# A change to a kernel

A Trainium2 kernel in raw Bass. Each change is traced through the code before it is run; then its result is given, and at the end why.

## The inputs

From the reference program:

~~~python
kernel_name = 'mk_seq_postln_d1_jaxref_r8_b17c87'
_drawn_inputs = setup_inputs
def setup_inputs(seed: int=0):
    np.random.seed(seed)
    _w = jnp.asarray
    def _L0_attn_setup():
        import jax, jax.numpy as jnp
        import numpy as np
        B, N, D = (8, 128, 512)
        H = 8
        HEAD_DIM = D // H
        E = HEAD_DIM // H
        key = jax.random.key(seed)
        ks = jax.random.split(key, 7)
        s = 0.02
        return {'x': jax.random.normal(ks[0], (B, N, D), dtype=jnp.float32), 'Wqk_w': jax.random.normal(ks[1], (2 * HEAD_DIM, D), dtype=jnp.float32) * s, 'Wqk_b': jnp.zeros((2 * HEAD_DIM,), dtype=jnp.float32), 'Wv_w': jax.random.normal(ks[2], (HEAD_DIM, D), dtype=jnp.float32) * s, 'Wv_b': jnp.zeros((HEAD_DIM,), dtype=jnp.float32), 'Wo_w': jax.random.normal(ks[3], (D, HEAD_DIM), dtype=jnp.float32) * s, 'Wo_b': jnp.zeros((D,), dtype=jnp.float32)}
    _L0_attn_in = _L0_attn_setup()
    def _L0_ffn_setup():
        import jax, jax.numpy as jnp
        import numpy as np
        H = 512
        I = 1792
        G = 128
        def dequant(q, s, g=G):
            O, In = q.shape
            return (q.reshape(O, In // g, g).astype(s.dtype) * s[:, :, None]).reshape(O, In)
        key = jax.random.key(seed)
        ks = jax.random.split(key, 7)
        x = jax.random.normal(ks[0], (2, 256, H), dtype=jnp.float32)
        def mk_qlinear(kq, ksc, out_d, in_d):
            q = jax.random.randint(kq, (out_d, in_d), -8, 8, dtype=jnp.int32)
            s = jax.random.uniform(ksc, (out_d, in_d // G), dtype=jnp.float32, minval=0.005, maxval=0.02)
            return (q, s)
        gate_q, gate_s = mk_qlinear(ks[1], ks[2], I, H)
        up_q, up_s = mk_qlinear(ks[3], ks[4], I, H)
        down_q, down_s = mk_qlinear(ks[5], ks[6], H, I)
        return {'x': x, 'gate_q': gate_q, 'gate_s': gate_s, 'up_q': up_q, 'up_s': up_s, 'down_q': down_q, 'down_s': down_s}
    _L0_ffn_in = _L0_ffn_setup()
    _d = {'L0_attn_x': _L0_attn_in['x'], 'L0_attn_Wqk_w': _L0_attn_in['Wqk_w'], 'L0_attn_Wqk_b': _L0_attn_in['Wqk_b'], 'L0_attn_Wv_w': _L0_attn_in['Wv_w'], 'L0_attn_Wv_b': _L0_attn_in['Wv_b'], 'L0_attn_Wo_w': _L0_attn_in['Wo_w'], 'L0_attn_Wo_b': _L0_attn_in['Wo_b'], 'L0_ffn_gate_q': _L0_ffn_in['gate_q'], 'L0_ffn_gate_s': _L0_ffn_in['gate_s'], 'L0_ffn_up_q': _L0_ffn_in['up_q'], 'L0_ffn_up_s': _L0_ffn_in['up_s'], 'L0_ffn_down_q': _L0_ffn_in['down_q'], 'L0_ffn_down_s': _L0_ffn_in['down_s']}
    _x0 = _d['L0_attn_x']
    _d['L0_attn_x'] = jax.random.normal(jax.random.fold_in(jax.random.key(seed), 1), (2, 1024, 512), dtype=_x0.dtype)
    del _x0
    return _d
def setup_inputs(seed=0):
    import zlib
    import numpy as np
    out = dict(_drawn_inputs(seed))
    spreads = {'L0_attn_Wqk_b': (0.0, 0.8), 'L0_attn_Wv_b': (0.0, 0.8), 'L0_attn_Wo_b': (0.0, 0.1)}
    factors = {'L0_attn_Wqk_w': 8.0, 'L0_attn_Wv_w': 8.0, 'L0_attn_Wo_w': 8.0}
    for name, (base, spread) in spreads.items():
        noise = np.random.default_rng([zlib.crc32(name.encode()), seed]).standard_normal(out[name].shape)
        drawn = base * np.exp(spread * noise) if base else spread * noise
        out[name] = jnp.asarray(drawn.astype(out[name].dtype))
    for name, factor in factors.items():
        out[name] = (out[name] * factor).astype(out[name].dtype)
    return out
~~~

## The kernel

This version passes the check below. Parts that the changes do not touch are left out, as marked.

~~~python
from contextlib import ExitStack
import numpy as np
import concourse.bass as bass
from concourse import mybir
ALU = mybir.AluOpType
ACT = mybir.ActivationFunctionType
F32 = mybir.dt.float32
F16 = mybir.dt.float16
I32 = mybir.dt.int32
AX = mybir.AxisListType
P = 128
B, N, D = 2, 1024, 512
T = B * N
H, E = 8, 8
HD = H * E
I = 1792
C = D // P
G = I // P
TB = 512
# ... lines 20 to 26 stand in the diff
PARTS = 4 * (1 + N // TB)
VC = 32
HG = 4
NG = H // HG
STEPS = NG * KT
# ... lines 32 to 38 stand in the diff
HELD = 4
# ... lines 40 to 46 stand in the diff
            return ctx.enter_context(nc.sbuf_tensor(name, shape, dt))
        def sem(name):
            return ctx.enter_context(nc.semaphore(name))
        stack = [sb(f"stack{b}", [P, 2 * TH * N], F16) for b in range(B)]
        qs = [stack[b][:, 0:TH * N].rearrange("p (k t n) -> p k t n", k=N // TB, t=TH) for b in range(B)]
        ks = [stack[b][:, TH * N:].rearrange("p (t n) -> p t n", t=TH) for b in range(B)]
# ... lines 53 to 61 left out
        gamma = sb("gamma", [P, B], F32)
        arena = sb("arena", [P, NB, C * TB], F32)
        xt = [arena[:, k, :].rearrange("p (c n) -> p c n", c=C) for k in range(2)]
        vst = [arena[:, 2 + b, :].rearrange("p (k h v) -> p k h v", k=KT, h=H) for b in range(B)]
        x1t = [arena[:, k, :].bitcast(F16).rearrange("p (t m n) -> p t m n", t=BT, n=P) for k in range(NB)]
        x1v = [arena[:, k, :].bitcast(F16).rearrange("p (t s c n) -> p s c t n", t=BT, s=2, c=C) for k in range(NB)]
        x1 = sb("x1", [P, T // P, D], F32)
# ... lines 69 to 71 left out
        wg = sb("wg", [P, C, I], F16)
        wu = sb("wu", [P, C, I], F16)
        pbuf = sb("pbuf", [P, 4, 2 * TB], F32)
        sg = [pbuf[:, 0, k * TB:(k + 1) * TB] for k in range(2)]
        wob = sb("wob", [P, BT, D], F32)
# ... lines 77 to 83 stand in the diff
        gs_s, us_s = [scales[:, k * G * C:(k + 1) * G * C].rearrange("p (g c) -> p g c", g=G) for k in range(2)]
        ds_s = scales[:, 2 * G * C:].rearrange("p (c g) -> p c g", c=C)
        small = sb("small", [P, 3 * G * C], F32)
        ratio = sb("ratio", [P, 3 * G * C], F32)
        gr, ur = [ratio[:, k * G * C:(k + 1) * G * C].rearrange("p (g c) -> p g c", g=G) for k in range(2)]
        dr = ratio[:, 2 * G * C:].rearrange("p (c g) -> p c g", c=C)
        ident = sb("ident", [P, P], F32)
        mhalf = sb("mhalf", [P, BT], F32)
# ... lines 92 to 99 stand in the diff
        mres = sb("mres", [P, HG * BT], F32)
        mp = sb("mp", [P, 2, 3 * HG * BT], F16)
        mrows = sb("mrows", [3 * HG * BT, 2, P], F16)
        ident16 = sb("ident16", [P, P], F16)
# ... lines 104 to 107 left out
        ps = ctx.enter_context(nc.psum_tensor("ps", [P, 8, TB], F32))
        bank = [ps[:, k, :] for k in range(8)]
        AVB = 6
        VTB = (3, AVB)
        gbank, ubank = (bank[4], bank[7]), (bank[5], bank[6])
        RING = (4, 5, 7)
        s_xt = [[sem(f"xt_loaded{k}_{c}") for c in range(C)] for k in range(2)]
        s_wqk = sem("qk_weights_loaded")
# ... lines 116 to 121 stand in the diff
        s_dq = sem("down_q_loaded")
        s_id = sem("identity_ready")
        s_fill = sem("stack1_filled")
        s_pick = sem("pick_columns_ready")
        s_zero = sem("v_zeroed")
# ... lines 127 to 140 left out
        s_low = sem("qk_low_ready")
        s_put = sem("rows_placed_in_psum")
# ... lines 143 to 149 stand in the diff
        s_mld = [sem(f"max_rows_in_stack{g}") for g in range(NG)]
        s_scf = sem("scores_full")
        s_exp = sem("exp_done")
        s_av = sem("av_step_done")
        s_ave = sem("av_evacuated")
        s_rec = sem("denominators_inverted")
        s_add = sem("attention_added")
# ... lines 157 to 163 left out
        s_x1t = [sem(f"x1t_turned{u}") for u in range(NB)]
# ... lines 165 to 174 left out
        s_tf = sem("results_turned")
        s_tr = sem("results_added")
# ... lines 177 to 221 stand in the diff
            return slice(part, part + 3, 2) if kind == 0 else slice(2 * part, 2 * part + 2)
        def place_rows(engine, jj):
            for kind in range(2):
                for part in range(2):
                    for slot in range(4)[half_slots(kind, part)]:
                        r, at = ROWS * jj + E * slot, kind * HD + jj * HD // 2
                        src = (high, low)[part][at:at + HD // 2, :]
                        if kind:
                            engine.dma_start(ks[1][r:r + E, :, :], src).then_inc(s_stk1[jj], 16)
# ... lines 231 to 234 left out
        def first_unit(n):
            u, r = divmod(n, H * BT * 2)
            g, r = divmod(r, FG)
            tt, r = divmod(r, BT * 4)
            qt, r = divmod(r, 4)
            half, jj = divmod(r, 2)
# ... lines 241 to 249 stand in the diff
                    blk = t // G - 1
                    turns[blk] = p
                    slots[p] = [[], [("turn", blk, 0)], [("turn", blk, 1)], [("turn", blk, 2), ("turn", blk, 3)]]
                elif t < TILES and t + LAG <= p:
# ... lines 254 to 258 left out
        slots, turns = slots_of_periods()
# ... lines 260 to 265 left out
        def _(sp):
            def load_xt(b):
                for k in range(2):
                    if b == 0 and k == 0:
                        sp.dma_start(wqk_s[:], wqkT).then_inc(s_wqk, 16)
                    for c in range(C):
                        q0 = (2 * b + k) * TB
                        sp.dma_start(xt[k][:, c, :], xT[c, :, q0:q0 + TB]).then_inc(s_xt[k][c], 16)
                    if b == 0 and k == 0:
                        sp.dma_start(bqk_s[:], bqk).then_inc(s_bqk, 16)
            load_xt(0)
            sp.dma_start(wv_s[:], wvT).then_inc(s_wv, 16)
            sp.dma_start(bv_s[:], bv).then_inc(s_wv, 16)
# ... lines 279 to 288 stand in the diff
                    sp.dma_start(qs[b][r:r + 3, k, 2 * g:2 * g + 2, :],
                                 mrows[6 * BT * jj:6 * BT * (jj + 1), f % 2, :]).then_inc(s_mld[g], 16)
            max_rows(0)
            sp.dma_start(gs_s[:], gs).then_inc(s_sc, 16)
            sp.dma_start(us_s[:], us).then_inc(s_sc, 16)
            sp.dma_start(ds_s[:], ds).then_inc(s_sc, 16)
            sp.dma_start(x1[:, 0:8, :], x[0:8].rearrange("t p n -> p t n")).then_inc(s_x[0], 16)
            sp.wait_ge(s_low, 3)
# ... lines 297 to 313 stand in the diff
                max_rows(f)
                if f == 5:
                    turn_x1(0)
            for u in range(1, NB):
                turn_x1(u)
            for blk in range(NB - 1):
                sp.wait_ge(s_res, BT * (blk + 1))
                sp.dma_start(out[blk * BT:(blk + 1) * BT].rearrange("t p n -> p t n"),
                             x1[:, blk * BT:(blk + 1) * BT, :]).then_inc(s_out, 16)
            for t in range(T // P - BT, T // P):
                sp.wait_ge(s_res, t + 1)
                sp.dma_start(out[t], x1[:, t, :]).then_inc(s_out, 16)
            sp.wait_ge(s_out, 16 * (NB - 1 + BT))
        @block.gpsimd
        def _(pool):
# ... lines 329 to 389 left out
            def x1_parts(u, t):
# ... lines 391 to 394 left out
                nc.gpsimd.tensor_copy(split[:, t, 0, :], x1[:, n, :]).then_inc(s_hi, 1)
# ... lines 396 to 398 left out
            def apply(n, done, tiles=range(BT)):
                pool.wait_ge(s_rstd, n + 1)
                for t in tiles:
                    x1_t = x1[:, (n % NB) * BT + t, :]
                    nc.gpsimd.tensor_scalar(x1_t, x1_t, mv[:, t, 0:1], rstd[:, t:t + 1], ALU.subtract, ALU.mult)\
# ... lines 404 to 415 stand in the diff
                        add_attention(u, t)
                if f == 4:
# ... lines 418 to 447 left out
        def _(act):
# ... lines 449 to 462 left out
            def high_parts(b):
# ... lines 464 to 466 left out
                for k in range(2):
                    cols = slice(k * TB, (k + 1) * TB)
                    if b:
# ... lines 470 to 472 left out
                        nc.scalar.activation(high[:, cols], qkf[:, cols], ACT.Copy).then_inc(s_high, 1)
# ... lines 474 to 476 left out
            def keep(n):
                kind, k, t = placed[n]
                act.wait_ge(s_put, n + 1)
                if kind:
                    nc.scalar.activation(ks[0][:, t, k * TB:(k + 1) * TB], bank[PUT[n % 3]], ACT.Identity,
# ... lines 482 to 516 stand in the diff
                    wo_out(u, k)
                if kind == "M":
                    max_out(u)
# ... lines 520 to 526 left out
                keep(n)
            project_v(0)
# ... lines 529 to 546 stand in the diff
                  .then_inc(s_gs[t % 2], 1)
            def silu(t):
# ... lines 549 to 553 left out
            def down_out(t, c):
                blk, i = divmod(t, G)
                act.wait_ge(s_df[c], t + 1)
                if i < G - 1:
                    dst, scl = bank[c], dr[:, c, i:i + 1]
                else:
                    dst, scl = y[:, blk % 2, c, :], ds_s[:, c, i:i + 1]
                    if blk >= 2:
                        act.wait_ge(s_tf, BT * (blk - 1))
# ... lines 563 to 570 stand in the diff
                if p < TILES:
                    scale_gate(p, 0)
# ... lines 573 to 583 left out
        def _(pe):
            def projections(b):
                def qk(k, c):
# ... lines 587 to 590 left out
                    mm = nc.tensor.matmul(bank[k], wqk_s[:, c, :], xt[k][:, c, :], start=(c == 0), stop=(c == C - 1))
                    if c == C - 1:
                        mm.then_inc(s_proj, 1)
                def v(c):
                    for k in range(2):
                        mm = nc.tensor.matmul(bank[2][k * HD:(k + 1) * HD, :], wv_s[:, c, :], xt[k][:, c, :],
# ... lines 597 to 621 left out
            def put(n):
                kind, k, t = placed[n]
# ... lines 624 to 629 left out
                for part in range(2):
                    mm = nc.tensor.matmul(bank[PUT[n % 3]], pick[:, kind, part, t, :],
                                          (high, low)[part][:, k * TB:(k + 1) * TB], start=(part == 0), stop=(part == 1))
                mm.then_inc(s_put, 1)
            def first_pass(n):
                u, g, tt, qt, half, jj = first_unit(n)
                b, k = divmod(u, N // TB)
                t = 2 * g + tt
                if b == 0 and qt == 0 and jj == 0:
                    pe.wait_ge(s_kept, 3 * t + 2 + half if k == 0 else 3 * TH + t + 1)
                elif n == 2 * H * BT * 2:
# ... lines 641 to 677 stand in the diff
                b, k = divmod(u, N // TB)
# ... lines 679 to 686 stand in the diff
                    pe.wait_ge(s_projr, 6)
# ... lines 688 to 697 stand in the diff
                pe.wait_ge(s_exp, 2 * n + 2)
                if n == 0:
# ... lines 700 to 709 stand in the diff
            pe.wait_ge(s_still, 1)
            for _ in range(10):
                nc.tensor.matmul(bank[7], still[:, 0:P], still[:], start=True, stop=True)
# ... lines 713 to 724 left out
            for n, use in enumerate(before):
                ring_use(*use)
# ... lines 727 to 743 stand in the diff
                    pe.wait_ge(s_gs[t % 2], C * (t // 2) + c)
                for a in range(2):
                    mm = nc.tensor.matmul(gbank[t % 2], wg[:, c, i * P:(i + 1) * P], x1v[blk][:, a, c, :, :],
                                          start=(c == 0 and a == 0), stop=(a == 1), skip_group_check=True)
                mm.then_inc(s_gf[t % 2], 1)
            def up(t, c):
                blk, i = divmod(t, G)
                if t >= 2 or c:
                    pe.wait_ge(s_us[t % 2], C * (t // 2) + c)
                elif t == 1:
                    pe.wait_ge(s_ave, NB * NG)
                for a in range(2):
                    mm = nc.tensor.matmul(ubank[t % 2], wu[:, c, i * P:(i + 1) * P], x1v[blk][:, a, c, :, :],
                                          start=(c == 0 and a == 0), stop=(a == 1), skip_group_check=True)
                mm.then_inc(s_uf[t % 2], 1)
            def down(t, c):
                blk, i = divmod(t, G)
                if c == 0:
# ... lines 762 to 768 stand in the diff
                    pe.wait_ge(s_tr, BT * (blk - 1) + c + 1)
                for a in range(2):
# ... lines 771 to 777 stand in the diff
                    mm = nc.tensor.transpose(bank[k][:, c * P:(c + 1) * P], y[:, blk % 2, c, k * P:(k + 1) * P],
                                             ident[:])
# ... lines 780 to 793 stand in the diff
                for k, (group, c) in enumerate(((gate, 0), (up, 0), (gate, 1), (up, 1))):
                    if p < TILES:
# ... lines 796 to 798 left out
                    slot(p, k)
        @block.vector
# ... lines 801 to 810 stand in the diff
                for k in range(2):
                    dve.wait_ge(s_projr, 3 * b + k + 1)
                    nc.vector.tensor_reduce(tops[:, k:k + 1], qkf[:, k * TB:(k + 1) * TB], AX.X, ALU.max,
# ... lines 814 to 816 left out
            def scale_row(b):
                dve.wait_ge(s_turned, b + 1)
                src = bank[3][0:1, 0:P].rearrange("p (a n) -> p a n", a=2)
                nc.vector.tensor_reduce(row[:, 0:2], src, AX.X, ALU.max).then_inc(s_row, 1)
# ... lines 821 to 829 left out
            def place_scales(b):
# ... lines 831 to 834 left out
                nc.vector.tensor_copy(gamma[:, b:b + 1], bank[3][:, P + 2:P + 3]).then_inc(s_unit, 1)
            def low_parts():
                dve.wait_ge(s_unit, 3)
                for k in range(2):
                    cols = slice(k * TB, (k + 1) * TB)
                    dve.wait_ge(s_high, k + 1)
                    nc.vector.scalar_tensor_tensor(out=low[:, cols], in0=qkf[:, cols], scalar=unit[:, 0:1],
                                                   in1=high[:, cols], op0=ALU.mult, op1=ALU.subtract).then_inc(s_low, 1)
            def place_v(b):
                dve.wait_ge(s_vt, b + 1)
                for k in range(2):
                    src = bank[VTB[b]].rearrange("p (t k h e) -> p t k h e", t=BT, k=2, h=H)[:, :, k, :, :]
                    nc.vector.tensor_copy(vst[b][:, k * BT:(k + 1) * BT, :, 0:E], src).then_inc(s_vc, 1)
# ... lines 848 to 871 stand in the diff
            def mean_variance(n):
                dve.wait_ge(s_bn, BT * (n + 1))
                if n > NB:
                    dve.wait_ge(s_res, BT * (n - NB))
# ... lines 876 to 886 left out
            def scale_ratios():
# ... lines 888 to 890 left out
                nc.vector.tensor_scalar(small[:], small[:], TINY * TINY / 4, TINY, ALU.is_lt, ALU.mult).then_inc(s_raw, 1)
                dve.wait_ge(s_raw, 2)
                nc.vector.tensor_tensor(scales[:], small[:], scales[:], ALU.add).then_inc(s_raw, 1)
# ... lines 894 to 896 left out
                for first, last, n in ((0, 2 * G * C, C), (2 * G * C, 3 * G * C, G)):
                    own, after, to = [tile[:, first:last].rearrange("p (a n) -> p a n", n=n)
                                      for tile in (scales, small, ratio)]
                    nc.vector.tensor_tensor(to[:, :, 0:n - 1], own[:, :, 0:n - 1], after[:, :, 1:n], ALU.mult)\
                      .then_inc(s_ratio, 1)
            row_maxima(0)
# ... lines 903 to 917 stand in the diff
                    row_maxima(1)
                if n == 38:
                    scale_row(1)
# ... lines 921 to 928 stand in the diff
                    for k in range(2):
# ... lines 930 to 936 stand in the diff
                if t == 0 and c == 0:
                    dve.wait_ge(s_ratio, 2)
                nc.vector.tensor_scalar(ubank[t % 2], ubank[t % 2], ur[:, t % G, c:c + 1], None, ALU.mult)\
                  .then_inc(s_us[t % 2], 1)
            def product(t):
                dve.wait_ge(s_uf[t % 2], C * (t // 2 + 1))
                dve.wait_ge(s_gs[t % 2], C * (t // 2 + 1))
                nc.vector.scalar_tensor_tensor(out=sg[t % 2], in0=ubank[t % 2], scalar=us_s[:, t % G, C - 1:C],
                                               in1=sg[t % 2], op0=ALU.mult, op1=ALU.mult).then_inc(s_us[t % 2], 1)
            def down_out(t, c):
                blk, i = divmod(t, G)
                dve.wait_ge(s_df[c], t + 1)
                if i < G - 1:
                    dst, scl = bank[c], dr[:, c, i:i + 1]
                else:
                    dst, scl = y[:, blk % 2, c, :], ds_s[:, c, i:i + 1]
                    if blk >= 2:
                        dve.wait_ge(s_tf, BT * (blk - 1))
                nc.vector.tensor_scalar(dst, bank[c], scl, None, ALU.mult).then_inc(s_dr[c], 1)
            def add_result(blk, k):
                n = BT * blk + k
                dve.wait_ge(s_tf, n + 1)
                nc.vector.tensor_tensor(x1[:, n, :], bank[k], x1[:, n, :], ALU.add).then_inc(s_tr, 1)
            def result_stats(blk, k):
                n = BT * blk + k
                dve.wait_ge(s_tr, n + 1)
# ... lines 963 to 970 stand in the diff
                        add_result(*args)
            for p in range(PERIODS):
# ... lines 973 to 1005 left out
            for k in range(BT):
                x1_t = x1[:, (NB - 1) * BT + k, :]
                dve.wait_ge(s_rstd, 2 * NB + k)
                nc.vector.tensor_scalar(x1_t, x1_t, mv[:, k, 0:1], rstd[:, k:k + 1], ALU.subtract, ALU.mult)\
                  .then_inc(s_res, 1)
def kernel(L0_attn_x, L0_attn_Wqk_w, L0_attn_Wqk_b, L0_attn_Wv_w, L0_attn_Wv_b, L0_attn_Wo_w, L0_attn_Wo_b,
# ... lines 1012 to 1014 left out
    x = np.asarray(L0_attn_x).reshape(T, D)
    wqk, bqk = np.asarray(L0_attn_Wqk_w), np.asarray(L0_attn_Wqk_b)
# ... lines 1017 to 1025 stand in the diff
        "wqkT": wqk.T.reshape(C, P, 2 * HD).transpose(1, 0, 2),
# ... lines 1027 to 1033 stand in the diff
        "us": np.asarray(L0_ffn_up_s).reshape(G, P, C).transpose(1, 0, 2),
        "dq": np.asarray(L0_ffn_down_q).T.reshape(G, P, D),
        "ds": np.asarray(L0_ffn_down_s).reshape(C, P, G).transpose(1, 0, 2),
# ... lines 1037 to 1039 left out
    args = [nc.dram_tensor(name, a.shape, mybir.dt.from_np(a.dtype), kind="ExternalInput").ap()
# ... lines 1041 to 1045 left out
~~~

## The check

Each version is built for the chip and then run in the instruction-level simulator with its race detector on. The run must end, and the outputs must be finite and agree with the reference within bounds. A version can fail by a data race, a semaphore race, a deadlock, NaN or inf, wrong values, a read of memory that it has not written, or a refusal by the build. The simulator fills memory that was never written with NaN and refuses most reads of bytes that still belong to an earlier tile.

## Change 1, to the kernel above

~~~diff
--- before.py
+++ after.py
@@ -20,7 +20,6 @@
 NB = T // TB
 BT = TB // P
 KT = N // P
-KR = 96
 TH = H // 2
 ROWS = P // 2
 MROW = 4 * E
@@ -32,7 +31,7 @@
 ALL = NB * STEPS
 FG = HG * BT * 2
 FIRST = NB * NG * FG
-AHEAD = FG + 12
+AHEAD = FG + 14
 TILES = NB * G
 LAG = 3
 NM = 6
@@ -40,7 +39,7 @@
 TINY = 2.0 ** -62
 EPS = 1e-5
 MINUS_ONES = float(np.array([0xBC00BC00], np.uint32).view(np.float32)[0])
-def build(nc, x, xT, wqkT, bqk, wvT, bv, woT, gq, gs, uq, us, dq, ds, out):
+def build(nc, x, xT, wqkT, bqk, wvT, bv, woT, bo, gq, gs, uq, us, dq, ds, out):
     ctx = ExitStack()
     with ctx:
         def sb(name, shape, dt):
@@ -77,7 +76,7 @@
         split = sb("split", [P, BT, 2, D], F16)
         wqk_s = sb("wqk_s", [P, C, 2 * HD], F32)
         wv_s = sb("wv_s", [P, C, HD], F32)
-        wo_s = sb("wo_s", [KR, D], F32)
+        wo_s = sb("wo_s", [2 * HD, D], F32)
         bqk_s = sb("bqk_s", [P, 1], F32)
         bv_s = sb("bv_s", [P, 1], F32)
         scales = sb("scales", [P, 3 * G * C], F32)
@@ -92,8 +91,8 @@
         warm = sb("warm", [P, 1], F32)
         still = sb("still", [P, TB], F16)
         avt = sb("avt", [P, 2, TB], F32)
-        att = sb("att", [P, BT, KR], F32)
-        attT = sb("attT", [KR, TB], F32)
+        att = sb("att", [P, BT, HD], F32)
+        attT = sb("attT", [2 * HD, TB // 2], F32)
         rec = sb("rec", [P, BT, HG], F32)
         mxh = sb("mxh", [P, 2, HG * BT, 2], F32)
         mx = sb("mx", [P, 2, HG * BT], F32)
@@ -116,6 +115,8 @@
         s_bqk = sem("qk_bias_loaded")
         s_wv = sem("v_weights_loaded")
         s_wo = sem("out_weights_loaded")
+        s_bo = sem("out_bias_loaded")
+        s_xb = sem("bias_added_to_x")
         s_x = [sem(f"x_loaded{b}") for b in range(B)]
         s_gu = sem("gate_up_loaded")
         s_sc = sem("ffn_scales_loaded")
@@ -143,7 +144,11 @@
         s_kept = sem("rows_kept_in_stack0")
         s_stk1 = [sem(f"rows_in_stack1_half{jj}") for jj in range(2)]
         s_rf = sem("ring_full")
-        s_rr = {"dve": sem("ring_read_by_dve"), "act": sem("ring_read_by_act")}
+        s_rr = sem("first_pass_reduced")
+        s_m0 = sem("first_max_turn_read")
+        s_of = sem("turn_full")
+        s_read = sem("turn_read_by_act")
+        s_norm = sem("attention_normalised")
         s_mxc = sem("maxima_combined")
         s_msp = sem("maxima_split")
         s_mrow = sem("max_parts_ready")
@@ -177,45 +182,59 @@
         s_res = sem("result_ready")
         s_out = sem("output_stored")
         block = ctx.enter_context(nc.Block())
-        def ring_at(n):
-            first = [("first", AHEAD + 4 * n + j, 0) for j in range(4) if AHEAD + 4 * n + j < FIRST]
-            other = []
+        def firsts_at(n, pair):
+            m = AHEAD + 4 * n + 2 * pair
+            return range(m, min(m + 2, FIRST))
+        before = [("first", n) for n in range(AHEAD)]
+        before.insert(FG + 6, ("M", 0))
+        ring_order = before + [("first", n) for n in range(AHEAD, FIRST)]
+        ring_index = {use: i for i, use in enumerate(ring_order)}
+        def ring_bank(*use):
+            return bank[RING[ring_index[use] % 3]]
+        def ring_count(*use):
+            return ring_index[use] + 1
+        def wait_ring_read(engine, kind, n):
+            if kind == "first":
+                engine.wait_ge(s_rr, n + 1)
+            else:
+                engine.wait_ge(s_m0, 1)
+        def turns_at(n, pair):
+            if pair == 0:
+                return []
             f, r = divmod(n + 3, KT)
             if r == 0 and f < NB * NG:
-                other.append(("M", f, 0))
+                return [("M", f, 0)]
             f, r = divmod(n - 9, KT)
-            if r == 0 and 0 <= f:
-                other.append(("avT", f, 0))
+            if r == 0 and f >= 0:
+                return [("avT", f, 0)]
             u, r = divmod(n - STEPS, STEPS)
-            if 0 <= u < NB - 1:
-                if r == 2:
-                    other.append(("attT", u, 0))
-                if r in WO_AT:
-                    other.append(("wo", u, WO_AT.index(r)))
-            return first + other
-        WO_AT = (4, 6, 7, 8)
-        before = [("first", n, 0) for n in range(AHEAD)]
-        before.insert(FG + 4, ("M", 0, 0))
-        tail = [("avT", NB * NG - 1, 0), ("attT", NB - 1, 0)] + [("wo", NB - 1, k) for k in range(BT)]
-        ring_order = before + [use for n in range(ALL) for use in ring_at(n)]
-        BEFORE_TAIL = len(ring_order)
-        ring_order = ring_order + tail
-        ring_index = {use: i for i, use in enumerate(ring_order)}
-        def ring_bank(*use):
-            i = ring_index[use]
-            return bank[RING[i % 3] if i < BEFORE_TAIL else (i - BEFORE_TAIL) % C]
-        def ring_count(*use):
-            return ring_index[use] + 1
-        def reader(use):
-            return "act" if use[0] in ("attT", "wo", "M") else "dve"
-        read_counts = []
-        for i, use in enumerate(ring_order):
-            read_counts.append(1 + sum(reader(other) == reader(use) for other in ring_order[:i]))
-        def wait_read(engine, *use):
-            engine.wait_ge(s_rr[reader(use)], read_counts[ring_index[use]])
-        def wait_ring_read(engine, end):
-            for name in ("dve", "act"):
-                engine.wait_ge(s_rr[name], sum(reader(use) == name for use in ring_order[:end]))
+            if 0 <= u < NB - 1 and r == 2:
+                return [("attT", u, 0)]
+            if 0 <= u < NB - 1 and r in WO_AT:
+                return [("wo", u, WO_AT.index(r))]
+            return []
+        WO_AT = (3, 4)
+        tail = [("avT", NB * NG - 1, 0), ("attT", NB - 1, 0), ("wo", NB - 1, 0), ("wo", NB - 1, 1)]
+        def in_shared_banks():
+            order = []
+            for n in range(ALL):
+                for pair in range(2):
+                    order += [("scores", n, pair)] + turns_at(n, pair)
+            return order + tail
+        shared = in_shared_banks()
+        shared_index = {use: i for i, use in enumerate(shared)}
+        all_turns = [use for use in shared if use[0] != "scores"]
+        turn_count = {use: i + 1 for i, use in enumerate(all_turns)}
+        out_count = {use: i + 1 for i, use in enumerate(use for use in all_turns if use[0] != "avT")}
+        def shared_banks(*use):
+            return 2 * (shared_index[use] % 2)
+        def wait_shared_read(engine, kind, n, k):
+            if kind == "scores":
+                engine.wait_ge(s_exp, 2 * n + k + 1)
+            elif kind == "avT":
+                engine.wait_ge(s_norm, n + 1)
+            else:
+                engine.wait_ge(s_read, out_count[kind, n, k])
         placed = [use for t in range(TH) for use in ((1, 0, t), (0, 0, t), (1, 1, t))] + [(0, 1, t) for t in range(TH)]
         PUT = (0, 1, AVB)
         def half_slots(kind, part):
@@ -241,9 +260,9 @@
             return u, g, tt, qt, half, jj
         def slots_of_periods():
             slots, turns, t = {}, {}, 0
-            ring = {0: [[tail[0]], [], [tail[1]], []], 1: [[use] for use in tail[2:6]]}
+            last = {0: [[], [tail[0]], [], [tail[1]]], 1: [[], [tail[2]], [], [tail[3]]]}
             for p in range(2 * TILES):
-                slots[p] = [[("ring", *use) for use in uses] for uses in ring.get(p, [[]] * C)]
+                slots[p] = [[("tail", *use) for use in uses] for uses in last.get(p, [[]] * C)]
                 if p < HELD or len(turns) == NB:
                     continue
                 if t and t % G == 0 and t // G - 1 not in turns:
@@ -279,10 +298,14 @@
             sp.wait_ge(s_proj, 3)
             load_xt(1)
             sp.dma_start(wo_s[:], woT).then_inc(s_wo, 16)
+            sp.dma_start(wob[:, 0, :], bo).then_inc(s_bo, 16)
             def max_rows(f):
                 u, g = divmod(f, NG)
-                sp.wait_ge(s_rr["act"], read_counts[ring_index["M", f, 0]])
-                sp.wait_ge(s_rf, ring_count("first", (f + 1) * FG - 1, 0))
+                if f:
+                    sp.wait_ge(s_read, out_count["M", f, 0])
+                else:
+                    sp.wait_ge(s_m0, 1)
+                sp.wait_ge(s_rf, ring_count("first", (f + 1) * FG - 1))
                 b, k = divmod(u, N // TB)
                 for jj in range(2):
                     r = ROWS * jj + MROW
@@ -297,17 +320,17 @@
             sp.wait_ge(s_fill, 6)
             place_rows(sp, 1)
             max_rows(1)
-            max_rows(2)
-            max_rows(3)
             for jj in range(2):
                 sp.wait_ge(s_stk1[jj], 16 * PARTS)
             sp.wait_ge(s_vt, B)
             sp.dma_start(x1[:, 8:16, :], x[8:16].rearrange("t p n -> p t n")).then_inc(s_x[1], 16)
+            max_rows(2)
+            max_rows(3)
             def turn_x1(u):
                 for t in range(BT):
                     sp.wait_ge(s_lo, BT * u + t + 1)
                     if u >= 2 and t == 0:
-                        sp.wait_ge(s_av, (u - 1) * 2 * STEPS)
+                        sp.wait_ge(s_av, 2 * (u - 1) * 2 * STEPS)
                     sp.dma_start_transpose(x1t[u][:, t, :, :], split[:, t, :, :].rearrange("p s d -> p (s d)"))\
                         .then_inc(s_x1t[u], 16)
             for f in range(4, NB * NG):
@@ -404,12 +427,19 @@
                       .then_inc(done, 1)
             def add_attention(u, t):
                 n = BT * u + t
-                if t == 0:
-                    pool.wait_ge(s_x[u * TB // N], 16)
-                wait_read(pool, "wo", u, t)
+                pool.wait_ge(s_xb, u * TB // N + 1)
+                pool.wait_ge(s_read, out_count["wo", u, t // 2])
                 nc.gpsimd.tensor_tensor(x1[:, n, :], wob[:, t, :], x1[:, n, :], ALU.add).then_inc(s_add, 1)
+            def add_bias(b):
+                pool.wait_ge(s_bo, 16)
+                pool.wait_ge(s_x[b], 16)
+                half = x1[:, b * N // P:(b + 1) * N // P, :]
+                nc.gpsimd.tensor_tensor(half, half, wob[:, 0:1, :].to_broadcast([P, N // P, D]), ALU.add)\
+                  .then_inc(s_xb, 1)
             for f in range(1, NB * NG):
                 split_max(f)
+                if f <= B:
+                    add_bias(f - 1)
                 u, odd = divmod(f - 3, 2)
                 if f >= 3 and odd == 0:
                     for t in range(BT):
@@ -482,35 +512,40 @@
                                          bias=kbias[:]).then_inc(s_kept, 1)
                 else:
                     nc.scalar.activation(qs[0][:, k, t, :], bank[PUT[n % 3]], ACT.Copy).then_inc(s_kept, 1)
-            def exps(n):
-                for pair in range(2):
-                    pi = 2 * n + pair
-                    act.wait_ge(s_scf, pi + 1)
-                    if n >= 2:
-                        act.wait_ge(s_av, n - 1)
-                    nc.scalar.activation(pbuf[:, pi % 4, :].rearrange("p (a n) -> p a n", a=2),
-                                         ps[:, 2 * (pi % 2):2 * (pi % 2) + 2, :], ACT.Exp,
-                                         scale=gamma[:, n // (ALL // B):n // (ALL // B) + 1]).then_inc(s_exp, 1)
+            def exps(n, pair):
+                pi, at = 2 * n + pair, shared_banks("scores", n, pair)
+                act.wait_ge(s_scf, pi + 1)
+                if n >= 2 and pair == 0:
+                    act.wait_ge(s_av, 2 * (n - 1))
+                nc.scalar.activation(pbuf[:, pi % 4, :].rearrange("p (a n) -> p a n", a=2), ps[:, at:at + 2, :], ACT.Exp,
+                                     scale=gamma[:, n // (ALL // B):n // (ALL // B) + 1]).then_inc(s_exp, 1)
             def av_out(f):
-                act.wait_ge(s_av, (f + 1) * KT)
+                act.wait_ge(s_av, 2 * (f + 1) * KT)
                 if f >= 2:
-                    act.wait_ge(s_rf, ring_count("avT", f - 2, 0))
+                    act.wait_ge(s_of, turn_count["avT", f - 2, 0])
                 nc.scalar.activation(avt[:, f % 2, :], bank[AVB], ACT.Copy).then_inc(s_ave, 1)
+            def first_max_out():
+                act.wait_ge(s_rf, ring_count("M", 0))
+                nc.scalar.activation(mrows[:, 0, :], ring_bank("M", 0)[0:3 * HG * BT, :].bitcast(F16)[:, 0:P],
+                                     ACT.Copy).then_inc(s_m0, 1)
             def max_out(f):
-                act.wait_ge(s_rf, ring_count("M", f, 0))
+                act.wait_ge(s_of, turn_count["M", f, 0])
                 if f >= 2:
                     act.wait_ge(s_mld[f % NG], 16 * 2 * (f // NG))
-                nc.scalar.activation(mrows[:, f % 2, :], ring_bank("M", f, 0)[0:3 * HG * BT, :].bitcast(F16)[:, 0:P],
-                                     ACT.Copy).then_inc(s_rr["act"], 1)
-            def wo_out(u, t):
-                act.wait_ge(s_rf, ring_count("wo", u, t))
+                src = bank[shared_banks("M", f, 0)][0:3 * HG * BT, :].bitcast(F16)[:, 0:P]
+                nc.scalar.activation(mrows[:, f % 2, :], src, ACT.Copy).then_inc(s_read, 1)
+            def wo_out(u, k):
+                act.wait_ge(s_of, turn_count["wo", u, k])
                 if u:
-                    act.wait_ge(s_add, BT * (u - 1) + t + 1)
-                nc.scalar.activation(wob[:, t, :], ring_bank("wo", u, t), ACT.Copy).then_inc(s_rr["act"], 1)
+                    act.wait_ge(s_add, BT * (u - 1) + 2 * k + 2)
+                elif k == 0:
+                    act.wait_ge(s_xb, B)
+                at = shared_banks("wo", u, k)
+                nc.scalar.activation(wob[:, 2 * k:2 * k + 2, :], ps[:, at:at + 2, :], ACT.Copy).then_inc(s_read, 1)
             def att_out(u):
-                act.wait_ge(s_rf, ring_count("attT", u, 0))
-                nc.scalar.activation(attT[:], ring_bank("attT", u, 0)[0:KR, :], ACT.Copy).then_inc(s_rr["act"], 1)
-            def ring_use(kind, u, k):
+                act.wait_ge(s_of, turn_count["attT", u, 0])
+                nc.scalar.activation(attT[:], bank[shared_banks("attT", u, 0)][:, 0:TB // 2], ACT.Copy).then_inc(s_read, 1)
+            def turn_out(kind, u, k):
                 if kind == "attT":
                     att_out(u)
                 if kind == "wo":
@@ -529,18 +564,19 @@
             for n in range(3, len(placed)):
                 keep(n)
             project_qk(1)
-            max_out(0)
+            first_max_out()
             project_v(1)
             high_parts(1)
             for n in range(ALL):
-                exps(n)
-                if n and n % KT == 0:
-                    av_out(n // KT - 1)
-                for use in ring_at(n):
-                    ring_use(*use)
+                for pair in range(2):
+                    exps(n, pair)
+                    if pair and n and n % KT == 0:
+                        av_out(n // KT - 1)
+                    for use in turns_at(n, pair):
+                        turn_out(*use)
             av_out(NB * NG - 1)
             act.wait_ge(s_ratio, 2)
-            act.wait_ge(s_av, ALL)
+            act.wait_ge(s_av, 2 * ALL)
             def scale_gate(t, c):
                 act.wait_ge(s_gf[t % 2], C * (t // 2) + c + 1)
                 nc.scalar.activation(gbank[t % 2], gbank[t % 2], ACT.Copy, scale=gr[:, t % G, c:c + 1])\
@@ -563,8 +599,8 @@
                 nc.scalar.activation(dst, bank[c], ACT.Copy, scale=scl).then_inc(s_dr[c], 1)
             def slot(p, k):
                 for what, *args in slots[p][k]:
-                    if what == "ring":
-                        ring_use(*args)
+                    if what == "tail":
+                        turn_out(*args)
                     if what == "down" and down_by_act(args[1]):
                         down_out(*args)
             for p in range(PERIODS):
@@ -641,37 +677,44 @@
                     for half1 in s_stk1:
                         pe.wait_ge(half1, 16 * PARTS)
                 rows = slice(ROWS * jj, ROWS * (jj + 1))
-                nc.tensor.matmul(ring_bank("first", n, 0), qs[b][rows, k, t, qt * P:(qt + 1) * P],
+                nc.tensor.matmul(ring_bank("first", n), qs[b][rows, k, t, qt * P:(qt + 1) * P],
                                  ks[b][rows, t, half * TB:(half + 1) * TB], start=True, stop=True).then_inc(s_rf, 1)
-            def ring_use(kind, u, k):
-                i = ring_index[kind, u, k]
-                if 3 <= i < BEFORE_TAIL:
-                    wait_read(pe, *ring_order[i - 3])
-                if (kind, u, k) == tail[0]:
-                    pe.wait_ge(s_exp, 2 * ALL)
-                if i >= BEFORE_TAIL + C:
-                    wait_read(pe, *ring_order[i - C])
-                dst = ring_bank(kind, u, k)
+            def turn_maxima(f, dst):
+                pe.wait_ge(s_mrow, f + 1)
+                return nc.tensor.transpose(dst[0:3 * HG * BT, :].bitcast(F16)[:, 0:P], mp[:, f % 2, :], ident16[:])
+            def ring_use(kind, n):
+                i = ring_index[kind, n]
+                if i >= 3:
+                    wait_ring_read(pe, *ring_order[i - 3])
                 if kind == "first":
-                    first_pass(u)
-                    return
+                    first_pass(n)
+                else:
+                    turn_maxima(0, ring_bank("M", 0)).then_inc(s_rf, 1)
+            def turn(kind, u, k):
+                i = shared_index[kind, u, k]
+                wait_shared_read(pe, *shared[i - 2])
+                at = shared_banks(kind, u, k)
+                dst = bank[at]
                 if kind == "M":
-                    pe.wait_ge(s_mrow, u + 1)
-                    mm = nc.tensor.transpose(dst[0:3 * HG * BT, :].bitcast(F16)[:, 0:P], mp[:, u % 2, :], ident16[:])
+                    mm = turn_maxima(u, dst)
                 elif kind == "avT":
                     pe.wait_ge(s_ave, u + 1)
                     for t in range(BT):
                         mm = nc.tensor.transpose(dst[:, t * P:(t + 1) * P], avt[:, u % 2, t * P:(t + 1) * P], ident[:])
                 elif kind == "attT":
-                    wait_read(pe, "avT", NG * u + 1, 0)
-                    for t in range(BT):
-                        mm = nc.tensor.transpose(dst[0:KR, t * P:(t + 1) * P], att[:, t, :], ident[:])
+                    pe.wait_ge(s_norm, NG * (u + 1))
+                    for t in range(0, BT, 2):
+                        mm = nc.tensor.transpose(dst[:, t * HD:(t + 2) * HD],
+                                                 att[:, t:t + 2, :].rearrange("p t n -> p (t n)"), ident[:])
                 else:
                     if k == 0:
                         pe.wait_ge(s_wo, 16)
-                        wait_read(pe, "attT", u, 0)
-                    mm = nc.tensor.matmul(dst, attT[:, k * P:(k + 1) * P], wo_s[:], start=True, stop=True)
-                mm.then_inc(s_rf, 1)
+                        pe.wait_ge(s_read, out_count["attT", u, 0])
+                    for j in range(2):
+                        rows = slice(j * HD, (j + 1) * HD)
+                        mm = nc.tensor.matmul(bank[at + j], attT[rows, k * P:(k + 1) * P], wo_s[rows, :],
+                                              start=True, stop=True)
+                mm.then_inc(s_of, 1)
             def scores(n, pair):
                 u, s = divmod(n, STEPS)
                 g, kt = divmod(s, KT)
@@ -679,8 +722,9 @@
                 pi = 2 * n + pair
                 if kt == 0 and pair == 0:
                     pe.wait_ge(s_mld[g], 16 * 2 * (u + 1))
+                at = shared_banks("scores", n, pair)
                 if pi >= 2:
-                    pe.wait_ge(s_exp, pi - 1)
+                    wait_shared_read(pe, *shared[shared_index["scores", n, pair] - 2])
                 elif pi == 0:
                     pe.wait_ge(s_projr, 5)
                 else:
@@ -688,10 +732,10 @@
                     pe.wait_ge(s_unit, 6)
                 for j in range(2):
                     rows, t = slice(ROWS * j, ROWS * (j + 1)), 2 * g + pair
-                    mm = nc.tensor.matmul(bank[2 * (pi % 2) + j], ks[b][rows, t, kt * P:(kt + 1) * P],
+                    mm = nc.tensor.matmul(bank[at + j], ks[b][rows, t, kt * P:(kt + 1) * P],
                                           qs[b][rows, k, t, :], start=True, stop=True)
                 mm.then_inc(s_scf, 1)
-            def av(n):
+            def av(n, half):
                 u, s = divmod(n, STEPS)
                 g, kt = divmod(s, KT)
                 b = u * TB // N
@@ -700,10 +744,11 @@
                     pe.wait_ge(s_vc, 2 * B)
                 if kt == 0 and n:
                     pe.wait_ge(s_ave, n // KT)
+                lo, hi = half * TB // 2, (half + 1) * TB // 2
                 for j in range(HG):
-                    mm = nc.tensor.matmul(bank[AVB][j * VC:(j + 1) * VC, :], vst[b][:, kt, g * HG + j, :],
-                                          pbuf[:, (2 * n + j // 2) % 4, (j % 2) * TB:(j % 2 + 1) * TB],
-                                          start=(kt == 0), stop=(kt == KT - 1))
+                    mm = nc.tensor.matmul(bank[AVB][j * VC:(j + 1) * VC, lo:hi], vst[b][:, kt, g * HG + j, :],
+                                          pbuf[:, (2 * n + j // 2) % 4, (j % 2) * TB + lo:(j % 2) * TB + hi],
+                                          start=(kt == 0 and half == 0), stop=(kt == KT - 1), skip_group_check=True)
                 mm.then_inc(s_av, 1)
             def piece(p):
                 p[0](*p[1:])
@@ -727,17 +772,16 @@
                 if later and (n < closely or n % 2):
                     piece(later.pop(0))
             for n in range(ALL):
-                uses = ring_at(n)
-                early = 2 if uses and uses[0][0] == "first" else 0
-                scores(n, 0)
-                for use in uses[0:early]:
-                    ring_use(*use)
-                scores(n, 1)
-                for use in uses[early:]:
-                    ring_use(*use)
-                if n:
-                    av(n - 1)
-            av(ALL - 1)
+                for pair in range(2):
+                    scores(n, pair)
+                    for m in firsts_at(n, pair):
+                        ring_use("first", m)
+                    for use in turns_at(n, pair):
+                        turn(*use)
+                    if n:
+                        av(n - 1, pair)
+            for half in range(2):
+                av(ALL - 1, half)
             def gate(t, c):
                 blk, i = divmod(t, G)
                 if t >= 2 or c:
@@ -762,7 +806,7 @@
                     pe.wait_ge(s_ml, t + 1)
                 if t == 0 and c == 0:
                     pe.wait_ge(s_dq, 32)
-                    wait_ring_read(pe, len(ring_order))
+                    pe.wait_ge(s_read, len(out_count))
                 if t:
                     pe.wait_ge(s_dr[c], t)
                 if i == 0 and blk:
@@ -771,7 +815,7 @@
                     mm = nc.tensor.matmul(bank[c], wd[:, i, c * P:(c + 1) * P], mparts[:, a, t % NM, :],
                                           start=(i == 0 and a == 0), stop=(a == 1), skip_group_check=True)
                 mm.then_inc(s_df[c], 1)
-            def turn(blk, k):
+            def turn_result(blk, k):
                 for c in range(C):
                     if k == 0:
                         pe.wait_ge(s_dr[c], G * (blk + 1))
@@ -780,14 +824,14 @@
                 mm.then_inc(s_tf, 1)
             def slot(p, k):
                 for what, *args in slots[p][k]:
-                    if what == "ring":
-                        ring_use(*args)
+                    if what == "tail":
+                        turn(*args)
                     elif what == "down":
                         down(*args)
                     else:
-                        turn(*args)
+                        turn_result(*args)
             pe.wait_ge(s_gu, 16 * 2 * C)
-            wait_ring_read(pe, BEFORE_TAIL)
+            wait_ring_read(pe, "first", FIRST - 1)
             for p in range(PERIODS):
                 if p < TILES and p % G == 0:
                     pe.wait_ge(s_x1t[p // G], 16 * BT)
@@ -801,10 +845,8 @@
         def _(dve):
             nc.vector.memset(still[:].bitcast(F32), 1.0).then_inc(s_still, 1)
             nc.vector.memset(mhalf[:], -0.5).then_inc(s_const, 1)
-            nc.vector.memset(att[:], 0.0).then_inc(s_zero, 1)
             nc.vector.memset(arena[:, 2:4, :], 0.0).then_inc(s_zero, 1)
-            dve.wait_ge(s_zero, 2)
-            nc.vector.memset(att[:, :, HD:HD + 1], 1.0)
+            dve.wait_ge(s_zero, 1)
             for b in range(B):
                 nc.vector.memset(vst[b][:, :, :, E:E + 1], float(HD) ** 0.5)
             def row_maxima(b):
@@ -848,24 +890,26 @@
             def reduce(n):
                 u, g, tt, qt, half, jj = first_unit(n)
                 f, qh = NG * u + g, (2 * jj + tt) * BT + qt
-                dve.wait_ge(s_rf, ring_count("first", n, 0))
-                nc.vector.tensor_reduce(mxh[:, f % 2, qh, half:half + 1], ring_bank("first", n, 0), AX.X, ALU.max)\
-                  .then_inc(s_rr["dve"], 1)
+                dve.wait_ge(s_rf, ring_count("first", n))
+                nc.vector.tensor_reduce(mxh[:, f % 2, qh, half:half + 1], ring_bank("first", n), AX.X, ALU.max)\
+                  .then_inc(s_rr, 1)
             def combine(f):
-                wait_read(dve, "first", (f + 1) * FG - 1, 0)
-                if f >= 2:
-                    dve.wait_ge(s_rf, ring_count("M", f - 2, 0))
+                wait_ring_read(dve, "first", (f + 1) * FG - 1)
+                if f == 2:
+                    dve.wait_ge(s_rf, ring_count("M", 0))
+                elif f > 2:
+                    dve.wait_ge(s_of, turn_count["M", f - 2, 0])
                 nc.vector.tensor_tensor(mx[:, f % 2, :], mxh[:, f % 2, :, 0], mxh[:, f % 2, :, 1], ALU.max)\
                   .then_inc(s_mxc, 1)
             def normalise(f):
-                dve.wait_ge(s_rf, ring_count("avT", f, 0))
+                dve.wait_ge(s_of, turn_count["avT", f, 0])
                 g = f % NG
-                src = ring_bank("avT", f, 0).rearrange("p (t h v) -> p t h v", t=BT, h=HG)
+                src = bank[shared_banks("avT", f, 0)].rearrange("p (t h v) -> p t h v", t=BT, h=HG)
                 nc.vector.reciprocal(rec[:], src[:, :, :, E]).then_inc(s_rec, 1)
                 dve.wait_ge(s_rec, f + 1)
                 dst = att[:, :, g * HG * E:(g + 1) * HG * E].rearrange("p t (h e) -> p t h e", h=HG)
                 nc.vector.tensor_tensor(dst, src[:, :, :, 0:E], rec[:].unsqueeze(3).to_broadcast([P, BT, HG, E]),
-                                        ALU.mult).then_inc(s_rr["dve"], 1)
+                                        ALU.mult).then_inc(s_norm, 1)
             def attention_stats(u, t):
                 dve.wait_ge(s_add, BT * u + t + 1)
                 nc.vector.bn_stats(st[:, t, :], x1[:, u * BT + t, :]).then_inc(s_bn, 1)
@@ -903,15 +947,13 @@
             scale_row(0)
             place_scales(0)
             low_parts()
-            def ring_use(kind, u, k):
-                if kind == "first":
-                    reduce(u)
-                    if (u + 1) % FG == 0:
-                        combine(u // FG)
-                elif kind == "avT":
-                    normalise(u)
+            def first(n):
+                reduce(n)
+                if (n + 1) % FG == 0:
+                    combine(n // FG)
             for n, use in enumerate(before):
-                ring_use(*use)
+                if use[0] == "first":
+                    first(use[1])
                 if n == 7:
                     place_v(0)
                 if n == 32:
@@ -921,8 +963,12 @@
                 if n == 43:
                     place_scales(1)
             for n in range(ALL):
-                for use in ring_at(n):
-                    ring_use(*use)
+                for pair in range(2):
+                    for m in firsts_at(n, pair):
+                        first(m)
+                    for kind, f, _ in turns_at(n, pair):
+                        if kind == "avT":
+                            normalise(f)
                 if n == 0:
                     place_v(1)
                 if n in (STEPS + 9, STEPS + 10):
@@ -930,7 +976,7 @@
                         attention_stats(0, 2 * (n - STEPS - 9) + k)
                 if n == STEPS + 10:
                     mean_variance(0)
-                if n == STEPS:
+                if n == ALL - KT:
                     scale_ratios()
             def scale_up(t, c):
                 dve.wait_ge(s_uf[t % 2], C * (t // 2) + c + 1)
@@ -963,8 +1009,9 @@
                 nc.vector.bn_stats(st[:, k, :], x1[:, n, :]).then_inc(s_bn, 1)
             def slot(p, k):
                 for what, *args in slots[p][k]:
-                    if what == "ring":
-                        ring_use(*args)
+                    if what == "tail":
+                        if args[0] == "avT":
+                            normalise(args[1])
                     elif what == "down" and not down_by_act(args[1]):
                         down_out(*args)
                     elif what == "turn" and args[0] < NB - 1:
@@ -1017,9 +1064,8 @@
     wqk = wqk.reshape(TH, 2, E, 2, D).transpose(3, 1, 2, 0, 4).reshape(2 * HD, D)
     bqk = bqk.reshape(TH, 2, E, 2).transpose(3, 1, 2, 0).reshape(2 * HD, 1)
     bv = np.asarray(L0_attn_Wv_b)
-    wo = np.zeros((KR, D), np.float32)
-    wo[0:HD] = np.asarray(L0_attn_Wo_w).T
-    wo[HD] = np.asarray(L0_attn_Wo_b)
+    wo = np.asarray(L0_attn_Wo_w).T
+    bo = np.asarray(L0_attn_Wo_b).reshape(1, D)
     arrays = {
         "x": x.reshape(T // P, P, D),
         "xT": x.T.reshape(C, P, T),
@@ -1027,7 +1073,8 @@
         "bqk": bqk,
         "wvT": np.asarray(L0_attn_Wv_w).T.reshape(C, P, HD).transpose(1, 0, 2),
         "bv": np.concatenate([bv, bv]).reshape(2 * HD, 1),
-        "woT": wo,
+        "woT": np.concatenate([wo, wo]),
+        "bo": np.broadcast_to(bo, (P, D)),
         "gq": np.asarray(L0_ffn_gate_q).T.reshape(C, P, I),
         "gs": np.asarray(L0_ffn_gate_s).reshape(G, P, C).transpose(1, 0, 2),
         "uq": np.asarray(L0_ffn_up_q).T.reshape(C, P, I),
~~~

### Trace

1. The hunks in order.
 - KR goes; AHEAD becomes 32+14 = 46.
 - `wo_s` becomes [128, D], `att` [P, 4, 64], `attT` [128, 256]. New semaphores: s_bo, s_xb, s_rr (single), s_m0, s_of, s_read, s_norm.
 - The ring in banks 4, 5, 7 keeps the first-pass units and ("M", 0). All other turns share bank pairs 0-1 and 2-3 with scores.
 - Tail slots change. SP loads `bo` into `wob[:, 0, :]`, moves max_rows(2) and (3), and doubles one s_av wait.
 - Pool gains `add_bias`. ACT splits exps by pair; wo_out evacuates two banks.
 - PE gets `turn` and a halved `av`. DVE drops the att memsets, and scale_ratios moves to n = 56. The host doubles `woT` and adds `bo`.

2. Collisions among turns. M f is at n = 8f-3 (5..53, f = 1..7), avT f at 8f+9 (9..57, f = 0..6), attT at 18, 34, 50, wo at 19, 20, 35, 36, 51, 52. No two share an n, so the early `return`s lose nothing. The tail takes avT 7, attT 3, wo 3.

3. Could the bank parity be overwritten early? Scores(n,0) at index i, scores(n,1) at i+1 and a turn at i+2 put the turn in the pair of scores(n,0). `wait_shared_read(pe, *shared[i - 2])` waits s_exp 2n+1. Scores(n+1,0) waits s_exp 2n+2, and scores(n+1,1) waits the turn's reader (s_norm, or s_read by out_count). At n = 18..20, scores(19,1) waits for attT's read and wo(0,0) for scores(19,0)'s exp. Each use is guarded by its predecessor's reader.

4. Counts. ACT raises s_read for M, attT and wo in `turns_at` order: 7+4+8 = 19 = len(out_count). PE raises s_of once per turn in the same order, and DVE raises s_norm once per f. M 0 is absent from `shared`, and each use of its count is special-cased: max_rows by s_m0, combine(2) by s_rf 39. Each of these semaphores has one incrementing engine.

5. pbuf reuse. Step n writes slots 2n%4 and 2n%4+1, last read by av(n-2). `act.wait_ge(s_av, 2 * (n - 1))` covers both halves, and pair 1 follows on the same queue. At n = 2 this is s_av 2, met by av(0,0) and av(0,1) during n = 1. PE does not need exps(2) before those, so no cycle.

6. Halved accumulation in bank 6: does half 1 lose its start? The Trainium skill's PSUM page says a first matmul clears the written bits over the whole bank in the quadrants it writes. Half 0 of kt = 0 starts, one quadrant per j. Half 1 then finds clear bits in columns 256..511 and overwrites; the later kt add. Half 0's data stays, since only bits are cleared, and its bits are not cleared again. A start on half 1 would have been fatal; `start=(kt == 0 and half == 0)` avoids it. Before the next group `pe.wait_ge(s_ave, n // KT)` protects the read.

7. av_out(f) runs at n = 8f+8 after pair 1 and needs s_av 16(f+1), reached by av(8f+7, 1) at the end of PE's n = 8f+8. That av waits only on exps already issued. avT at 8f+9 waits s_ave f+1. No loop.

8. attT. Transposing att[:, t:t+2] merged to 128 columns puts tile t in rows 0-63 and tile t+1 in rows 64-127, at columns 0:128 and 128:256. wo k, j takes rows 64j and columns 128k with `wo_s` rows 64j: tile 2k+j. wo_s holds two copies of the weights. The two row tiles write different banks (at, at+1). `att` has no unwritten column: both g write 32 each, and attT waits s_norm 2(u+1). Its rewrite by normalise(2u+2) follows avT at 16u+25, behind attT at 16u+18 in PE's completion order.

9. Bias. `wob[:, 0, :]` is loaded under s_bo. add_bias(0) runs after split_max(1), add_bias(1) after split_max(2), each behind s_x. wo_out(0,0) overwrites slot 0 at n = 19 after `s_xb` B = 2; wo_out(0,1) writes slots 2-3 only. Later u wait s_add 4(u-1)+2k+2, both tiles of the pair. add_attention waits s_xb 1 for u = 0, 1 and 2 for u = 2, 3.

10. Would add_bias(1) stall the pool for ever? It needs x1[8:16], which SP now loads before max_rows(2). The load waits on s_stk1 and s_vt, then max_rows(2) waits for M 2's read at n = 13. With the old order SP would have sat in max_rows(3), needing split_max(3), behind add_bias(1): a cycle. The move removes it. Whether x1[8:16] aliases staging tensors is in left-out lines; the s_stk1 and s_vt waits still precede the load.

11. Ring supply. M 1 at n = 5 needs first 63; before n = 5, 46+20 = 66 are issued. M 7 at n = 53 needs 255; 46+212 exceeds it. reduce gives s_rr n+1, and combine waits s_rr 32(f+1). combine(f>2) waits s_of for M f-2, long issued (M 5 at 37, combine(7) near 52).

12. M 0 moves from index 36 to 38 in `before`. ACT runs first_max_out before project_v(1). Could a piece at n = 37, now ahead of M 0, need project_v(1)? That would deadlock. The piece list and `closely` are left out, so the question stays open. On the ring side, index 41 waits s_m0 1 and ACT waits s_rf 39, posted earlier. DVE skips M, and its index-based calls keep their slots.

13. SP's turn_x1: u = 2 waits s_av 64, i.e. av through n = 31, the last reader of vst[0]; u = 3 waits 128 = 2*ALL. Both match the doubled increments.

14. Tail. 128 scores and 23 turns put avT 7 at index 151 (bank 2), attT at 152 (bank 0), wo at 153 (banks 2-3) and 154 (banks 0-1). wo(3,0) waits s_norm 8 and attT's read; wo(3,1) waits that read too. down(0,0) waits s_read 19 and comes from period 4. Gate banks 4 and 7 and up bank 5 wait for first 255's reduce; up bank 6 waits s_ave 8. The loop order in ACT's and DVE's periods is partly left out.

15. s_zero now counts 1, and the printed wait asks 1. scale_ratios at n = 56 still precedes ACT's s_ratio wait, after its exps. The tensors shrink: att by 512 B and attT by 1024 B per partition. `build` has bo after woT, as does `arrays`.

16. Weighing: no printed line breaks. The riskiest new access is half 1 of av onto bank 6, closed by the start on half 0 alone. The remaining exposure is the unseen piece order around M 0, which would be a deadlock. The forecast is a pass.

Verdict before the run: it passes the check (chance of passing: 79 in 100).

### Result

The version passed the check. It also gave the right result on a Trainium2 chip.

## Why change 1 passed

A near version failed with a semaphore race:

~~~text
SemaphoreRace: SP (I-7542) waits for semaphore $193 output_stored >= 112, which can be met by SP (I-164) (incremented it to 35), SP (I-166) (incremented it to 51), SP (I-168) (incremented it to 67), SP (I-170) (incremented it to 83), SP (I-172) (incremented it to 99), SP (I-174) (incremented it to 115) and also by SP (I-166) (incremented it to 51), SP (I-168) (incremented it to 67), SP (I-170) (incremented it to 83), SP (I-172) (incremented it to 99), SP (I-174) (incremented it to 115), SP (I-176) (incremented it to 131): on hardware the wait may pass after either.
~~~

From that version to this one (the hunks that bear on the fault; 5 others are left out):

~~~diff
--- before.py
+++ after.py
@@ -148,5 +148,5 @@
         s_m0 = sem("first_max_turn_read")
         s_of = sem("turn_full")
-        s_out = sem("turn_read_by_act")
+        s_read = sem("turn_read_by_act")
         s_norm = sem("attention_normalised")
         s_mxc = sem("maxima_combined")
@@ -534,5 +534,5 @@
                     act.wait_ge(s_mld[f % NG], 16 * 2 * (f // NG))
                 src = bank[shared_banks("M", f, 0)][0:3 * HG * BT, :].bitcast(F16)[:, 0:P]
-                nc.scalar.activation(mrows[:, f % 2, :], src, ACT.Copy).then_inc(s_out, 1)
+                nc.scalar.activation(mrows[:, f % 2, :], src, ACT.Copy).then_inc(s_read, 1)
             def wo_out(u, k):
                 act.wait_ge(s_of, turn_count["wo", u, k])
@@ -542,8 +542,8 @@
                     act.wait_ge(s_xb, B)
                 at = shared_banks("wo", u, k)
-                nc.scalar.activation(wob[:, 2 * k:2 * k + 2, :], ps[:, at:at + 2, :], ACT.Copy).then_inc(s_out, 1)
+                nc.scalar.activation(wob[:, 2 * k:2 * k + 2, :], ps[:, at:at + 2, :], ACT.Copy).then_inc(s_read, 1)
             def att_out(u):
                 act.wait_ge(s_of, turn_count["attT", u, 0])
-                nc.scalar.activation(attT[:], bank[shared_banks("attT", u, 0)][:, 0:TB // 2], ACT.Copy).then_inc(s_out, 1)
+                nc.scalar.activation(attT[:], bank[shared_banks("attT", u, 0)][:, 0:TB // 2], ACT.Copy).then_inc(s_read, 1)
             def turn_out(kind, u, k):
                 if kind == "attT":
~~~

The change adds a count that ACT raises as it reads turns: 7 M, 4 attT and 8 wo, 19 in all. It must not be raised on a semaphore with a wait that it can wrongly help to meet. Here `s_read = sem("turn_read_by_act")` gives it one, and `s_out = sem("output_stored")` is raised only by the stores.

SP stores 3 + 4 = 7 times at 16 each, so `sp.wait_ge(s_out, 16 * (NB - 1 + BT))` asks 112. That is the full total, reached only when every store has landed.

In the near version the first name was `s_out` too. The later `s_out = sem("output_stored")` rebound it before the engine blocks were written, so ACT's `.then_inc(s_out, 1)` raised the semaphore of the stores. The message shows this: the first store takes `$193 output_stored` to 35 = 19 + 16, and the next ones to 51, 67, 83, 99, 115 and 131. With ACT's 19, any six stores make 19 + 96 = 115, which already meets the wait for 112. The message names two such sets of six: the first six stores (I-164 to I-174) and the last six (I-166 to I-176).

The deciding rule is the message's: a wait must not be one that can also be met with an increment that it did not count and that is ordered neither after the wait nor after the increments that it counted. The Trainium skill's DMA page gives the hardware side: only the full completion count shows that all data has landed. The near version's behaviour on a chip was not run.

The trace in hindsight. The forecast was right. Step 4 came nearest: it counted 7+4+8 = 19 against `len(out_count)` and gave each of its semaphores one incrementing engine. It never set `s_read` beside `s_out` or summed the final wait for 112, which is where the near version broke. Steps 3, 6 and 10 close the bank rotation, the halved accumulation and the load that add_bias(1) needs.

Step 12 left the piece order around M 0 open, and step 14 the period loops, both on left-out lines. The pass settles both for deadlock in the simulator, and the chip run gave the right result. Step 10's old-order cycle was not run.

To carry over. When a change adds a semaphore in a long list of Python names, check that no later line rebinds the name, and sum every increment on it against its last wait: a wait for all the stores must equal their whole total.
